# A change to a kernel

A Trainium2 kernel in raw Bass. Each change is traced through the code before it is run; then its result is given, and at the end why.

## The inputs

The reference program's inputs, by name, type and shape:

~~~text
L0_attn_x: float32 [2, 2048, 128]
L0_attn_time_decay: float32 [128]
L0_attn_time_first: float32 [128]
L0_attn_time_shift: float32 [1, 1, 128]
L0_attn_Wk: float32 [128, 128]
L0_attn_Wv: float32 [128, 128]
L0_attn_Wr: float32 [128, 128]
L0_attn_Wck: float32 [512, 128]
L0_attn_Wcv: float32 [128, 512]
L0_attn_Wcr: float32 [128, 128]
L0_attn_ln1_w: float32 [128]
L0_attn_ln1_b: float32 [128]
L0_attn_ln2_w: float32 [128]
L0_attn_ln2_b: float32 [128]
L0_ffn_w1_w: float32 [512, 128]
L0_ffn_w1_s: float32 [512]
L0_ffn_w2_w: float32 [512, 128]
L0_ffn_w2_s: float32 [512]
L0_ffn_h1_w: float32 [512, 512]
L0_ffn_h1_s: float32 [512]
L0_ffn_h2_w: float32 [512, 512]
L0_ffn_h2_s: float32 [512]
L0_ffn_w3_w: float32 [128, 512]
L0_ffn_w3_s: float32 [128]
L1_attn_W_in: float32 [128, 512]
L1_attn_conv_w: float32 [4, 1, 256]
L1_attn_conv_b: float32 [256]
L1_attn_W_x: float32 [256, 96]
L1_attn_W_dt: float32 [64, 256]
L1_attn_b_dt: float32 [256]
L1_attn_A_log: float32 [256, 16]
L1_attn_D: float32 [256]
L1_attn_W_out: float32 [256, 128]
L1_ffn_gate_w: float32 [128, 8]
L1_ffn_gate_b: float32 [8]
L1_ffn_w1: float32 [8, 128, 512]
L1_ffn_w3: float32 [8, 128, 512]
L1_ffn_w2: float32 [8, 512, 128]
~~~

## The kernel

This version passes the check below. Parts that the changes do not touch are left out, as marked.

~~~python
from contextlib import ExitStack, contextmanager
import concourse.bass as bass
from concourse import mybir
F32 = mybir.dt.float32
BF16 = mybir.dt.bfloat16
F16 = mybir.dt.float16
ALU = mybir.AluOpType
ACT = mybir.ActivationFunctionType
AX = mybir.AxisListType
P = 128
B = 2
T = 2048
# ... lines 13 to 15 left out
FC = FFN // P
# ... lines 17 to 23 left out
WS = 64.0
# ... lines 25 to 38 left out
def build(nc, xT, vecs, att_w, cv_w, tern_w, hid_w, w3_w, ssm_w, dt_w, moe_w13, moe_w2, gate_w, consts, selectors, iota_c, outT,
          last_phase=4):
    ctx = ExitStack()
    with ctx:
        def sb(name, shape, dt=F32, scope=ctx):
            return scope.enter_context(nc.sbuf_tensor(name, shape, dt))
        def sem(name):
            return ctx.enter_context(nc.semaphore(name))
# ... lines 47 to 122 left out
def semaphores_of_phase(nc, prefix, names):
    sems = {n: nc.alloc_semaphore(name=prefix + n) for n in names}
    yield sems
    nc.clear_and_free_semaphores(list(sems.values()))
    nc.all_engine_barrier()
def phase_time_mix(nc, G):
    vec, X, XA, G2, col, ds = G.vec, G.X, G.XA, G.G2, G.col, G.ds
    mem = ExitStack()
    with mem:
        def sb(name, shape, dt=F32):
            return mem.enter_context(nc.sbuf_tensor(name, shape, dt))
# ... lines 134 to 154 left out
        names = ("carry_init centred squared variance logs rstd xn ln1 tsg mixed keys gates_in values maxima steps argA argB "
                 "factors sums logsum dist argC argD decays vweight gate bv numer diff blend shift gated added "
                 "centred2 squared2 variance2 log2 rstd2 scaled2 carried carried_sums").split()
        S = mem.enter_context(semaphores_of_phase(nc, "tm_", names))
# ... lines 159 to 178 left out
        def _(pe):
# ... lines 180 to 211 left out
            def values(t):
                for b in range(B):
                    if t == 0:
                        pe.wait_ge(S["logs"], 2 * at(1, b))
                    else:
                        pe.wait_ge(S["diff"], at(t - 1, b))
                    nc.tensor.matmul(V[b][:], G.attw[:, 1, :], mix[:, b, :], start=True, stop=True)\
                      .then_inc(S["values"], 1)
# ... lines 220 to 242 left out
            values(0)
            for t in range(NT):
# ... lines 245 to 255 left out
                if t + 1 < NT:
                    values(t + 1)
# ... lines 258 to 260 left out
        def _(act):
# ... lines 262 to 310 left out
            def gate(t):
                for b in range(B):
                    act.wait_ge(S["gates_in"], at(t, b))
                    if t >= 2:
                        act.wait_ge(S["gated"], at(t - 2, b))
# ... lines 316 to 340 left out
        def _(pool):
            for t in range(NT):
                for b in range(B):
                    pool.wait_ge(S["shift"], at(t, b))
                    pool.wait_ge(S["gate"], at(t, b))
                    nc.gpsimd.tensor_tensor(o[:, b, :], o[:, b, :], rs[:, t % 2, b, :], ALU.mult).then_inc(S["gated"], 1)
                    pool.wait_ge(S["gated"], at(t, b))
# ... lines 348 to 350 left out
        def _(dve):
# ... lines 352 to 357 left out
            nc.vector.tensor_tensor(G.ts_m_b, col("time_shift"), col("ln1_b"), ALU.subtract).then_inc(S["carry_init"], 1)
# ... lines 359 to 379 left out
            def shift_and_mix(t):
                for b in range(B):
                    dve.wait_ge(S["ln1"], at(t, b))
                    if t >= 1:
                        dve.wait_ge(S["values"], at(t - 1, b))
                        dve.wait_ge(S["gates_in"], at(t - 1, b))
                    nc.vector.tensor_scalar(tsg[:, b, :], run[:, b, 0, 0:N], col("time_shift"), col("ln1_b"),
                                            ALU.mult, ALU.subtract).then_inc(S["tsg"], 1)
                for b in range(B):
                    dve.wait_ge(S["tsg"], at(t, b))
                    nc.vector.scalar_tensor_tensor(out=mix[:, b, :], in0=run[:, b, 0, 1:N + 1], scalar=G.one_p_ts,
                                                   in1=tsg[:, b, :], op0=ALU.mult,
                                                   op1=ALU.subtract).then_inc(S["mixed"], 1)
# ... lines 393 to 397 left out
            def steps(t):
                for b in range(B):
                    dve.wait_ge(S["maxima"], at(t, b))
                    nc.vector.tensor_tensor(xx[:, b, :], K[b][:], run[:, b, 1, 0:N], ALU.subtract).then_inc(S["steps"], 1)
# ... lines 402 to 419 left out
            def distances(t):
                for b in range(B):
# ... lines 422 to 424 left out
                    nc.vector.tensor_tensor(dd[:, b, :], lns[:, b, :], xx[:, b, :], ALU.subtract).then_inc(S["dist"], 1)
# ... lines 426 to 430 left out
            def weigh_values(t):
                for b in range(B):
                    dve.wait_ge(S["decays"], at(t, b))
                    dve.wait_ge(S["values"], at(t, b))
# ... lines 435 to 440 left out
            def blend(t):
                for b in range(B):
# ... lines 443 to 445 left out
                    nc.vector.tensor_tensor(o[:, b, :], V[b][:], run[:, b, 3, 0:N], ALU.subtract).then_inc(S["diff"], 1)
# ... lines 447 to 486 left out
def phase_ffn(nc, G):
# ... lines 488 to 491 left out
    with mem:
        def sb(name, shape, dt=F32):
            return mem.enter_context(nc.sbuf_tensor(name, shape, dt))
# ... lines 495 to 522 left out
        w3_hi = sb("w3_hi2", [P, FC * P], F16)
        w3_lo = sb("w3_lo2", [P, FC * P], F16)
        M = [mem.enter_context(nc.psum_tensor(f"pM2_{b}", [P, N], F32)) for b in range(B)]
        Y = [mem.enter_context(nc.psum_tensor(f"pY2_{b}", [P, N], F32)) for b in range(B)]
# ... lines 527 to 532 left out
        names = ("scaled_w3 centred_w3 w3_high w3_low scales w_high w_low tsg mixed mix_high mix_low keys relus squares "
                 "keys_high keys_low gate_in gate values gated residual "
                 "centredA squaredA varianceA logA rstdA scaledA addedA "
                 "centredB squaredB varianceB logB rstdB normedB z_high z_low "
                 "up silus hidden hidden_high hidden_low up1 gelu1 gelu1_high gelu1_low up2 gelu2 gelu2_high gelu2_low "
                 "down squaredC varianceC logC rstdC scaledC addedC diag spread taps halo").split()
        S = mem.enter_context(semaphores_of_phase(nc, "ffn_", names))
        block = mem.enter_context(nc.Block())
        def at(t, b):
            return t * B + (b + 1)
        def nth(t, b, f):
            return t * (B * FC) + (b * FC + f + 1)
        GROUPS = 2 * B * FC
        BANK = (0, 1, 2, 0, 1, 2, 0, 1, 2, 3, 0, 1, 2, 3, 0, 1)
        def group(g):
            return g // (B * FC), (g // FC) % B, g % FC
        def group_before(g):
            return max((i for i in range(g) if BANK[i] == BANK[g]), default=None)
        KEYS_AFTER = {0: ((0, 0),), 1: ((0, 1), (0, 2)), 2: ((0, 3),), 3: ((1, 0),), 4: ((1, 1),), 5: ((1, 2),), 6: ((1, 3),)}
        def key_bank(b, f):
            return Y[1] if (b, f) == (0, 2) else R[3]
        def key(b, f):
            return (b * FC + f) % KEYS
        @block.tensor
        def _(pe):
            def product(out, w_hi, w_lo, x_hi, x_lo, start, stop):
                nc.tensor.matmul(out, w_hi, x_hi, start=start, stop=False)
                nc.tensor.matmul(out, w_hi, x_lo, start=False, stop=False)
                return nc.tensor.matmul(out, w_lo, x_hi, start=False, stop=stop)
            pe.wait_ge(G.ffn_loaded, 64)
            pe.wait_ge(S["scaled_w3"], 1)
            for f in range(FC):
                last = nc.tensor.matmul(Y[0][:, f * P:(f + 1) * P], G.w3w[:, f * P:(f + 1) * P], G.centre,
                                        start=True, stop=True)
            last.then_inc(S["centred_w3"], 1)
            def key_product(t, b, f, bank):
                pe.wait_ge(S["mix_low"], at(t, b))
                product(bank[:], att_hi[:, 1 + f, :], att_lo[:, 1 + f, :], mix_hi[:, b, :], mix_lo[:, b, :],
                        True, True).then_inc(S["keys"], 1)
            def gate(t, b):
                product(M[b][:], att_hi[:, 0, :], att_lo[:, 0, :], mix_hi[:, b, :], mix_lo[:, b, :],
                        True, True).then_inc(S["gate_in"], 1)
            def values(t, b):
                for f in range(FC):
                    pe.wait_ge(S["keys_low"], nth(t, b, f))
                    last = product(Y[b][:], cv_hi[:, f, :], cv_lo[:, f, :], K_hi[:, key(b, f), :], K_lo[:, key(b, f), :],
                                   f == 0, f == FC - 1)
                last.then_inc(S["values"], 1)
            def centre_A(t, b):
                pe.wait_ge(S["residual"], at(t, b))
                nc.tensor.matmul(M[b][:], G.centre, z[:, b, :], start=True, stop=True).then_inc(S["centredA"], 1)
            def variance_A(t, b):
                pe.wait_ge(S["squaredA"], at(t, b))
                nc.tensor.matmul(Y[b][:], G.ones, sq[:, b, :], start=True, stop=True).then_inc(S["varianceA"], 1)
            def centre_B(t, b):
                pe.wait_ge(S["addedA"], at(t, b))
                nc.tensor.matmul(M[b][:], G.centre, X[:, b, ds(t)], start=True, stop=True).then_inc(S["centredB"], 1)
            def variance_B(t, b):
                pe.wait_ge(S["squaredB"], at(t, b))
                nc.tensor.matmul(Y[b][:], G.ones, sq[:, b, :], start=True, stop=True).then_inc(S["varianceB"], 1)
            def variance_C(t, b):
                pe.wait_ge(S["squaredC"], at(t, b))
                nc.tensor.matmul(Y[b][:], G.ones, sq[:, b, :], start=True, stop=True).then_inc(S["varianceC"], 1)
            def head():
                pe.wait_ge(S["w_low"], ATT)
                for b in range(B):
                    for f in range(FC):
# ... lines 600 to 618 stand in the diff
                    if (b, f) == (0, 2):
                        if not first:
                            pe.wait_ge(S["logC"], at(t - 2, 1))
                    elif (b, f) == (0, 0):
                        pe.wait_ge(S["hidden"], nth(t - 1, B - 1, FC - 1))
                    else:
                        pe.wait_ge(S["squares"], nth(t, b, f) - (2 if (b, f) == (0, 3) else 1))
                    key_product(t, b, f, key_bank(b, f))
                if g in (2, 3):
                    if not first:
                        pe.wait_ge(S["scaledC"], at(t - 2, g - 2))
                    gate(t, g - 2)
                if g == 4:
                    values(t, 0)
                if g == 5:
                    centre_A(t, 0)
                if g == 6:
                    variance_A(t, 0)
                if g == 8:
                    centre_B(t, 0)
                    values(t, 1)
                if g == 9:
                    centre_A(t, 1)
                if g == 10:
                    variance_B(t, 0)
                    variance_A(t, 1)
                if g == 13:
                    centre_B(t, 1)
                if g == 14:
                    variance_B(t, 1)
            def body(t, first, last_):
                pe.wait_ge(S["w_low"], TERN)
                for b in range(B):
                    pe.wait_ge(S["z_low"], at(t, b))
                    for f in range(FC):
                        i = b * FC + f
                        if i >= 2:
                            pe.wait_ge(S["hidden"], t * (B * FC) + (i - 1))
                        elif first:
                            pe.wait_ge(S["squares"], B * FC)
                        else:
                            pe.wait_ge(S["gelu2"], t * (B * FC))
                        for w in range(2):
                            last = product(R[2 * (i % 2) + w][:], tern_hi[:, w, f * P:(f + 1) * P],
                                           tern_lo[:, w, f * P:(f + 1) * P], z_hi[:, b, :], z_lo[:, b, :], True, True)
                        last.then_inc(S["up"], 1)
                        if i == 1 and not first:
                            for c in range(B):
                                variance_C(t - 1, c)
                pe.wait_ge(S["w_low"], ALL)
                for g in range(GROUPS):
                    layer, b, o = group(g)
                    hi, lo, ready, up = ((A_hi, A_lo, S["hidden_low"], S["up1"]), (B_hi, B_lo, S["gelu1_low"], S["up2"]))[layer]
                    g_before = group_before(g)
                    if g_before is not None:
                        pe.wait_ge((S["gelu1"], S["gelu2"])[g_before // (B * FC)],
                                   t * (B * FC) + (g_before % (B * FC) + 1))
                    elif BANK[g] < 3:
                        pe.wait_ge(S["hidden"], nth(t, B - 1, FC - 2 + BANK[g] // 2))
                    elif not last_:
                        pe.wait_ge(S["squares"], nth(t + 1, B - 1, FC - 1))
                    for k in range(FC):
# ... lines 681 to 686 left out
                    if not last_:
                        head_after(t + 1, g, first)
                for b in range(B):
                    if not last_:
                        pe.wait_ge(S["normedB"], at(t + 1, b))
                    elif not first:
                        pe.wait_ge(S["scaledC"], at(t - 1, b))
                    for k in range(FC):
                        pe.wait_ge(S["gelu2_low"], nth(t, b, k))
                        last = product(M[b][:], w3_hi[:, k * P:(k + 1) * P], w3_lo[:, k * P:(k + 1) * P],
                                       A_hi[:, b, k, :], A_lo[:, b, k, :], k == 0, k == FC - 1)
                    last.then_inc(S["down"], 1)
            head()
# ... lines 700 to 702 left out
            body(NT - 1, False, True)
            pe.wait_ge(S["gelu2"], NT * B * FC)
            nc.tensor.matmul(R[0][:], G.centre, X[:, 0, 0:N], start=True, stop=True).then_inc(G.ssm["centred"], 1)
            for c in range(CB):
                pe.wait_ge(S["diag"], c + 1)
                nc.tensor.matmul(R[1 + c][:], G.ones, stage[:, c, :], start=True, stop=True).then_inc(S["spread"], 1)
            pe.wait_ge(G.ssm["squared"], 1)
            nc.tensor.matmul(R[3][:], G.ones, z[:, 0, :], start=True, stop=True).then_inc(G.ssm["variance"], 1)
            for b in range(B):
                variance_C(NT - 1, b)
            pe.wait_ge(G.ssm["normed"], 1)
            pe.wait_ge(S["taps"], CB)
            for c in range(CB):
                nc.tensor.matmul(R[1 + c][:], G.win[:, (CB + c) * P:(CB + c + 1) * P], G.xn3[:, TAPS - 1:],
                                 start=True, stop=True).then_inc(G.ssm["projected"], 1)
            pe.wait_ge(G.ssm["logs"], 1)
            for c in range(CB):
                for k in range(TAPS):
                    last = nc.tensor.matmul(R[3 - 3 * c][:], G.convw[:, c, k, :], G.xn3[:, k:k + N],
                                            start=k == 0, stop=k == TAPS - 1)
                last.then_inc(G.ssm["conv"], 1)
        @block.scalar
        def _(act):
            def square(b, src, done, ready, count, scale=1.0):
                act.wait_ge(ready, count)
                nc.scalar.activation(sq[:, b, :], src[:], ACT.Square, scale=scale).then_inc(done, 1)
            def inverse_root(b, src, variance, log, done, count):
                act.wait_ge(variance, count)
                nc.scalar.activation(lnv[:, b, :], src[:], ACT.Ln, bias=G.eps_c).then_inc(log, 1)
                act.wait_ge(log, count)
                nc.scalar.activation(rstd[:, b, :], lnv[:, b, :], ACT.Exp, scale=-0.5).then_inc(done, 1)
            def weights_high(i):
                w, hi, _ = weights[i]
                nc.scalar.activation(hi, w, ACT.Copy, scale=WS).then_inc(S["w_high"], 1)
            def key_relu(t, b, f, bank):
                i = b * FC + f
                act.wait_ge(S["keys"], nth(t, b, f))
                if i >= 2:
                    act.wait_ge(S["squares"], t * (B * FC) + (i - 1))
                nc.scalar.activation(relu[:, i % 2, :], bank[:], ACT.Relu, scale=KS / (WS * WS)).then_inc(S["relus"], 1)
            def gate(t, b):
                act.wait_ge(S["gate_in"], at(t, b))
                nc.scalar.activation(rc[:, b, :], M[b][:], ACT.Tanh, scale=0.5 / WS).then_inc(S["gate"], 1)
            def square_A(t, b):
                square(b, M[b], S["squaredA"], S["centredA"], at(t, b))
            def square_B(t, b):
                square(b, M[b], S["squaredB"], S["centredB"], at(t, b))
            def square_C(t, b):
                square(b, M[b], S["squaredC"], S["down"], at(t, b), 1.0 / (WS * G2S))
            def inverse_root_A(t, b):
                inverse_root(b, Y[b], S["varianceA"], S["logA"], S["rstdA"], at(t, b))
            def inverse_root_B(t, b):
                inverse_root(b, Y[b], S["varianceB"], S["logB"], S["rstdB"], at(t, b))
            def inverse_root_C(t, b):
                inverse_root(b, Y[b], S["varianceC"], S["logC"], S["rstdC"], at(t, b))
            def head():
                act.wait_ge(G.ffn_loaded, 64)
                weights_high(0)
                act.wait_ge(S["centred_w3"], 1)
                nc.scalar.activation(w3_hi[:, :], Y[0][:], ACT.Copy, scale=WS).then_inc(S["w3_high"], 1)
                weights_high(1)
                act.preload_act_table_set("gelu_and_others")
# ... lines 765 to 783 stand in the diff
                    key_relu(t, b, f, key_bank(b, f))
                if g in (2, 3):
                    gate(t, g - 2)
                if g == 5:
                    square_A(t, 0)
                if g == 6:
                    act.preload_act_table_set("natural_log_exp_and_others")
                    inverse_root_A(t, 0)
                    act.preload_act_table_set("gelu_and_others")
                if g == 8:
                    square_B(t, 0)
                if g == 9:
                    square_A(t, 1)
                if g == 10:
                    act.preload_act_table_set("natural_log_exp_and_others")
                    inverse_root_B(t, 0)
                    inverse_root_A(t, 1)
                    act.preload_act_table_set("gelu_and_others")
                if g == 13:
                    square_B(t, 1)
                if g == 14:
                    act.preload_act_table_set("natural_log_exp_and_others")
                    inverse_root_B(t, 1)
                    act.preload_act_table_set("gelu_and_others")
            def body(t, first, last_):
                if not first:
                    for b in range(B):
                        square_C(t - 1, b)
                for b in range(B):
                    for f in range(FC):
                        i = b * FC + f
                        act.wait_ge(S["up"], nth(t, b, f))
                        if i >= 2:
                            act.wait_ge(S["hidden"], t * (B * FC) + (i - 1))
                        nc.scalar.activation(silu[:, i % 2, :], R[2 * (i % 2)][:], ACT.Silu,
                                             scale=col("w1_s", f)).then_inc(S["silus"], 1)
                if not first:
                    act.preload_act_table_set("natural_log_exp_and_others")
                    for b in range(B):
                        inverse_root_C(t - 1, b)
                act.preload_act_table_set("gelu_and_others")
                for g in range(GROUPS):
                    layer, b, o = group(g)
                    scales, up, done, low_before, low = (
                        ("h1_s", S["up1"], S["gelu1"], S["hidden_low"], S["gelu1_low"]),
                        ("h2_s", S["up2"], S["gelu2"], S["gelu1_low"], S["gelu2_low"]))[layer]
                    act.wait_ge(up, nth(t, b, o))
                    act.wait_ge(low if b else low_before, nth(t, b - 1 if b else B - 1, o))
                    nc.scalar.activation(stage[:, o, :], R[BANK[g]][:], ACT.Gelu, scale=col(scales, o)).then_inc(done, 1)
                    if not last_:
                        head_after(t + 1, g)
            head()
            body(0, True, False)
            with act.Fori(1, NT - 1) as t:
                body(t, False, False)
            body(NT - 1, False, True)
            act.preload_act_table_set("natural_log_exp_and_others")
            for b in range(B):
                square_C(NT - 1, b)
            act.wait_ge(G.ssm["centred"], 1)
            nc.scalar.activation(z[:, 0, :], R[0][:], ACT.Square).then_inc(G.ssm["squared"], 1)
            act.wait_ge(G.ssm["variance"], 1)
            nc.scalar.activation(mix[:, 0, :], R[3][:], ACT.Ln, bias=G.eps_c).then_inc(G.ssm["logs"], 1)
            act.wait_ge(G.ssm["logs"], 1)
            nc.scalar.activation(mix[:, 0, :], mix[:, 0, :], ACT.Exp, scale=-0.5).then_inc(G.ssm["rstd"], 1)
            for b in range(B):
                inverse_root_C(NT - 1, b)
            for c in range(CB):
                act.wait_ge(G.ssm["projected"], c + 1)
                nc.scalar.activation(G.sgate3[:, c, :], R[1 + c][:], ACT.Silu).then_inc(G.ssm["gates"], 1)
            act.wait_ge(G.ssm["conv"], 1)
            nc.scalar.activation(G.h3[:, 0, :], R[3][:], ACT.Silu, bias=col("conv_b", 0)).then_inc(G.ssm["parked"], CB)
            act.wait_ge(G.ssm["conv"], 2)
            nc.scalar.activation(G.h3[:, 1, :], R[0][:], ACT.Silu, bias=col("conv_b", 1)).then_inc(G.ssm["h"], 1)
            act.preload_act_table_set("natural_log_exp_and_others")
        @block.gpsimd
        def _(pool):
            def mix_low(t, b):
                pool.wait_ge(S["mix_high"], at(t, b))
                nc.gpsimd.tensor_tensor(mix_lo[:, b, :], mix[:, b, :], mix_hi[:, b, :], ALU.subtract)\
                  .then_inc(S["mix_low"], 1)
            def keys_low(t, b):
                for f in range(FC):
                    pool.wait_ge(S["keys_high"], nth(t, b, f))
                    nc.gpsimd.tensor_tensor(K_lo[:, key(b, f), :], kstage[:, f % 2, :], K_hi[:, key(b, f), :], ALU.subtract)\
                      .then_inc(S["keys_low"], 1)
            def hidden_low(t, b):
                for f in range(FC):
                    pool.wait_ge(S["hidden_high"], nth(t, b, f))
                    nc.gpsimd.tensor_tensor(A_lo[:, b, f, :], stage[:, f, :], A_hi[:, b, f, :], ALU.subtract)\
                      .then_inc(S["hidden_low"], 1)
# ... lines 875 to 885 stand in the diff
                for b in range(B):
                    hidden_low(t, b)
                for b in range(B):
                    keys_low(t + 1, b)
                for b in range(B):
                    z_low(t + 1, b)
            for b in range(B):
                hidden_low(NT - 1, b)
        @block.vector
        def _(dve):
            def weights_low(i):
                w, hi, lo = weights[i]
                dve.wait_ge(S["w_high"], i + 1)
                nc.vector.scalar_tensor_tensor(out=lo, in0=w, scalar=WS, in1=hi, op0=ALU.mult, op1=ALU.subtract)\
                  .then_inc(S["w_low"], 1)
            def scale(b, src, ready, done, count, dst, factor=1.0):
                dve.wait_ge(ready, count)
                nc.vector.scalar_tensor_tensor(out=dst, in0=src[:], scalar=factor, in1=rstd[:, b, :],
                                               op0=ALU.mult, op1=ALU.mult).then_inc(done, 1)
# ... lines 905 to 921 stand in the diff
                i = b * FC + f
                dve.wait_ge(S["relus"], nth(t, b, f))
                if not isinstance(t, int) or t or i >= 2:
                    dve.wait_ge(S["keys_low"], nth(t, b, f) - 2)
                nc.vector.tensor_tensor(kstage[:, i % 2, :], bank[:], relu[:, i % 2, :], ALU.mult).then_inc(S["squares"], 1)
            def key_high(t, b, f):
                dve.wait_ge(S["squares"], nth(t, b, f))
                if b * FC + f >= KEYS:
                    dve.wait_ge(S["values"], at(t, 0))
                nc.vector.tensor_scalar(K_hi[:, key(b, f), :], kstage[:, f % 2, :], 1.0, None, ALU.mult)\
                  .then_inc(S["keys_high"], 1)
            def gated(t, b):
                dve.wait_ge(S["values"], at(t, b))
                dve.wait_ge(S["gate"], at(t, b))
                nc.vector.scalar_tensor_tensor(out=rc[:, b, :], in0=rc[:, b, :], scalar=1.0, in1=Y[b][:],
                                               op0=ALU.add, op1=ALU.mult).then_inc(S["gated"], 1)
            def residual(t, b):
                dve.wait_ge(S["gated"], at(t, b))
                nc.vector.scalar_tensor_tensor(out=z[:, b, :], in0=rc[:, b, :], scalar=0.5 / (WS * KS),
                                               in1=XA[:, b, ds(t)], op0=ALU.mult, op1=ALU.add).then_inc(S["residual"], 1)
            def scale_A(t, b):
                scale(b, M[b], S["rstdA"], S["scaledA"], at(t, b), scaled[:, b, :])
            def add_A(t, b):
                add_residual(t, b, S["scaledA"], S["addedA"])
            def normalise_B(t, b):
                scale(b, M[b], S["rstdB"], S["normedB"], at(t, b), z[:, b, :])
            def z_high(t, b):
                dve.wait_ge(S["normedB"], at(t, b))
                nc.vector.tensor_copy(z_hi[:, b, :], z[:, b, :]).then_inc(S["z_high"], 1)
            def scale_C(t, b):
                scale(b, M[b], S["rstdC"], S["scaledC"], at(t, b), scaled[:, b, :], 1.0 / (WS * G2S))
            def add_C(t, b):
                add_residual(t, b, S["scaledC"], S["addedC"])
# ... lines 955 to 991 stand in the diff
                    gated(t, 0)
                    residual(t, 0)
                if g == 6:
                    scale_A(t, 0)
                    add_A(t, 0)
                if g == 8:
                    gated(t, 1)
                    residual(t, 1)
                if g == 10:
                    normalise_B(t, 0)
                    scale_A(t, 1)
                    z_high(t, 0)
                    add_A(t, 1)
                if g == 14:
                    normalise_B(t, 1)
# ... lines 1007 to 1013 stand in the diff
                        dve.wait_ge(S["silus"], nth(t, b, f))
                        if b:
                            dve.wait_ge(S["hidden_low"], nth(t, 0, f))
                        elif not first:
                            dve.wait_ge(S["gelu2_low"], nth(t - 1, B - 1, f))
                        nc.vector.scalar_tensor_tensor(out=stage[:, f, :], in0=R[2 * (i % 2) + 1][:],
                                                       scalar=col("w2_s", f), in1=silu[:, i % 2, :],
                                                       op0=ALU.mult, op1=ALU.mult).then_inc(S["hidden"], 1)
                    if i:
                        b, f = (i - 1) // FC, (i - 1) % FC
# ... lines 1024 to 1030 stand in the diff
                        add_C(t - 1, b)
                for g in range(GROUPS):
                    layer, b, o = group(g)
                    staged, high, low, hi, lo, factor = ((S["gelu1"], S["gelu1_high"], S["gelu1_low"], B_hi, B_lo, G1S),
                                                         (S["gelu2"], S["gelu2_high"], S["gelu2_low"], A_hi, A_lo, G2S))[layer]
                    dve.wait_ge(staged, nth(t, b, o))
                    nc.vector.tensor_scalar(hi[:, b, o, :], stage[:, o, :], factor, None, ALU.mult).then_inc(high, 1)
                    keys_ = () if last_ else KEYS_AFTER.get(g, ())
                    for kb, kf in keys_:
                        key_square(t + 1, kb, kf, key_bank(kb, kf))
                    dve.wait_ge(high, nth(t, b, o))
                    nc.vector.scalar_tensor_tensor(out=lo[:, b, o, :], in0=stage[:, o, :], scalar=factor,
                                                   in1=hi[:, b, o, :], op0=ALU.mult, op1=ALU.subtract).then_inc(low, 1)
                    for kb, kf in keys_:
                        key_high(t + 1, kb, kf)
                    if not last_:
                        head_after(t + 1, g)
            head()
            body(0, True, False)
            with dve.Fori(1, NT - 1) as t:
                body(t, False, False)
            body(NT - 1, False, True)
            dve.wait_ge(G.ssm_loaded, 48)
            dve.wait_ge(S["gelu2_low"], NT * B * FC)
            for c in range(CB):
                for k in range(TAPS):
                    last = nc.vector.tensor_scalar(stage[:, c, k * P:(k + 1) * P], G.ident, col("conv_w", k * CB + c),
                                                   None, ALU.mult)
                last.then_inc(S["diag"], 1)
            nc.vector.memset(G.xn3[:, 0:TAPS - 1], 0.0).then_inc(S["halo"], 1)
            for c in range(CB):
                dve.wait_ge(S["spread"], c + 1)
                nc.vector.scalar_tensor_tensor(out=G.convw[:, c, :, :], in0=R[1 + c][:].rearrange("p (k m) -> p k m", k=TAPS),
                                               scalar=float(P),
                                               in1=G.win[:, c * P:(c + 1) * P].unsqueeze(1).to_broadcast([P, TAPS, P]),
                                               op0=ALU.mult, op1=ALU.mult).then_inc(S["taps"], 1)
            dve.wait_ge(S["halo"], 1)
            dve.wait_ge(G.ssm["rstd"], 1)
            nc.vector.tensor_tensor(G.xn3[:, TAPS - 1:], R[0][:], mix[:, 0, :], ALU.mult).then_inc(G.ssm["normed"], 1)
            for b in range(B):
                scale_C(NT - 1, b)
            for b in range(B):
                add_C(NT - 1, b)
def tiles(engine, body):
    for b in range(B):
        body(0, b)
    with engine.Fori(1, NT - 1) as t:
        for b in range(B):
            body(t, b)
    for b in range(B):
        body(NT - 1, b)
def is_first(t, b):
    return isinstance(t, int) and t == 0 and b == 0
def is_start(t):
    return isinstance(t, int) and t == 0
def is_last(t, b):
    return isinstance(t, int) and t == NT - 1 and b == B - 1
def before(t, b):
    return (t, b - 1) if b else (t - 1, B - 1)
def after(t, b):
    return (t, b + 1) if b < B - 1 else (t + 1, 0)
def wait_past(engine, semaphore, count):
    if not isinstance(count, int) or count > 0:
        engine.wait_ge(semaphore, count)
def phase_ssm(nc, G):
# ... lines 1096 to 1100 left out
    with mem:
        def sb(name, shape, dt=F32):
            return mem.enter_context(nc.sbuf_tensor(name, shape, dt))
# ... lines 1104 to 1128 left out
        S = G.ssm
# ... lines 1130 to 1259 left out
        def _(act):
# ... lines 1261 to 1337 left out
            def split_weights(t, b, k):
                act.wait_ge(S[f"w_in{k}"], at(t, b) * 16)
                nc.scalar.activation(G.moe_hi[:, piece(t, b, k), :].rearrange("p a m -> p (a m)"), raw[:, k, :], ACT.Copy,
                                     scale=WS).then_inc(S["w_high"], 1)
                nc.scalar.activation(raw[:, k, :], raw[:, k, :], ACT.Copy, scale=WS).then_inc(S["w_scaled"], 1)
# ... lines 1343 to 1361 left out
        def _(pool):
            def prep(t, b, step):
                if step == 0:
                    pool.wait_ge(S["whole"], at(t, b))
                    nc.gpsimd.tensor_tensor(rest[:, b, :], rest[:, b, :], split[:, b, :], ALU.subtract)\
                      .then_inc(S["rest1"], 1)
                elif step == 1:
                    pool.wait_ge(S["split2"], at(t, b))
                    nc.gpsimd.tensor_tensor(split[0:BC, b, :], rest[0:BC, b, :], split[0:BC, b, :], ALU.subtract)\
# ... lines 1371 to 1406 left out
            def split_weights(t, b, k):
                pool.wait_ge(S["w_scaled"], 2 * at(t, b) - 1 + k)
                nc.gpsimd.tensor_tensor(G.moe_lo[:, piece(t, b, k), :].rearrange("p a m -> p (a m)"), raw[:, k, :],
                                        G.moe_hi[:, piece(t, b, k), :].rearrange("p a m -> p (a m)"), ALU.subtract)\
# ... lines 1411 to 1415 left out
        def _(dve):
# ... lines 1417 to 1473 left out
            for c in range(CB):
                last = nc.vector.tensor_scalar(G.wout[:, c, :], G.wout[:, c, :], wsum[:, c:c + 1], None, ALU.subtract)
            last.then_inc(S["wcentred"], 1)
            dve.wait_ge(S["whole"], 1)
            nc.vector.tensor_tensor(rest[:, 0, :], rest[:, 0, :], split[:, 0, :], ALU.subtract).then_inc(S["rest1"], 1)
# ... lines 1479 to 1481 left out
            nc.vector.tensor_tensor(split[0:BC, 0, :], rest[0:BC, 0, :], split[0:BC, 0, :], ALU.subtract)\
# ... lines 1483 to 1495 left out
def phase_moe(nc, G):
# ... lines 1497 to 1500 left out
    CHUNKS = GROUPS * TC
# ... lines 1502 to 1512 left out
    with mem:
        def sb(name, shape, dt=F32):
            return mem.enter_context(nc.sbuf_tensor(name, shape, dt))
# ... lines 1516 to 1538 left out
        first = sb("first4", [P, CHUNKS])
# ... lines 1540 to 1591 left out
        Y = mem.enter_context(nc.psum_tensor("pY4", [P, 2, N], F32))
# ... lines 1593 to 1596 left out
        listed = Y[:, 0, 0:2 * COLS]
# ... lines 1598 to 1604 left out
        S = mem.enter_context(semaphores_of_phase(nc, "moe_", names))
# ... lines 1606 to 1628 left out
        def _(pe):
# ... lines 1630 to 1638 left out
            def variance(i):
# ... lines 1640 to 1642 left out
                nc.tensor.matmul(Y[:, i % 2, :], G.ones, sq[:, i % 2, :], start=True, stop=True)\
# ... lines 1644 to 1715 left out
            def down(n, e):
# ... lines 1717 to 1720 left out
                for h in range(2):
                    m = slice((2 * u + h) * P, (2 * u + h + 1) * P)
                    w_hi, w_lo = of_expert(w2_hi, e, m), of_expert(w2_lo, e, m)
                    for r in range(2):
                        out = Y[:, i % 2, r * P:(r + 1) * P]
# ... lines 1726 to 1755 left out
        def _(act):
# ... lines 1757 to 1761 left out
            def inverse_root(i):
                act.wait_ge(S["variance"], i + 1)
                nc.scalar.activation(lnv[:, i % 2, :], Y[:, i % 2, :], ACT.Ln, bias=G.eps_c).then_inc(S["logs"], 1)
# ... lines 1765 to 1805 left out
            def put_y(i):
# ... lines 1807 to 1809 left out
                nc.scalar.activation(y[:, i % YR, :, :].rearrange("p r d -> p (r d)"), Y[:, i % 2, 0:2 * P], ACT.Copy,
                                     scale=1.0 / WS).then_inc(S["y_out"], 1)
            for n in range(UNITS):
# ... lines 1813 to 1816 left out
                nc.scalar.activation(silu[:, u, :], R1[:, u, :], ACT.Silu, scale=1.0 / WS).then_inc(S["silus"], 1)
# ... lines 1818 to 1844 left out
        def _(pool):
# ... lines 1846 to 1848 left out
            for i in range(GROUPS):
# ... lines 1850 to 1852 left out
                nc.gpsimd.tensor_tensor(xn_lo[:, i % 2, :], xn[:, i % 2, :], xn_hi[:, i % 2, :], ALU.subtract)\
# ... lines 1854 to 1892 left out
        def _(dve):
# ... lines 1894 to 1943 left out
            nc.vector.tensor_reduce(first[:, :], last_expert(equal[:, :, :]), AX.X, ALU.max).then_inc(S["first1"], 1)
            dve.wait_ge(S["first1"], 1)
            nc.vector.tensor_tensor(picks[:, 0, :, :], rev_all, over_experts(first[:, :]), ALU.is_equal)\
# ... lines 1947 to 1953 left out
            nc.vector.tensor_tensor(gap[:, :], best[:, 1, :], best[:, 0, :], ALU.subtract).then_inc(S["gap"], 1)
# ... lines 1955 to 1959 left out
            nc.vector.tensor_reduce(first[:, :], last_expert(equal[:, :, :]), AX.X, ALU.max).then_inc(S["first2"], 1)
            dve.wait_ge(S["first2"], 1)
            nc.vector.tensor_tensor(picks[:, 1, :, :], rev_all, over_experts(first[:, :]), ALU.is_equal)\
# ... lines 1963 to 1982 left out
            nc.vector.tensor_tensor(tiles_from[:, :], tiles_to[:, :], tiles_of[:, :], ALU.subtract)\
# ... lines 1984 to 2052 left out
            def hid_low_part(n):
# ... lines 2054 to 2056 left out
                nc.vector.tensor_tensor(hid_lo[:, n % HR, :], hid[:, n % HR, :], hid_hi[:, n % HR, :], ALU.subtract)\
                  .then_inc(S["hid_low"], 1)
            take_x(0)
            for n in range(UNITS):
# ... lines 2061 to 2064 left out
                nc.vector.scalar_tensor_tensor(out=hid[:, n % HR, :], in0=R3[:, u, :], scalar=1.0 / WS,
# ... lines 2066 to 2158 left out
~~~

## The check

Each version is built for the chip and then run in the instruction-level simulator with its race detector on. The run must end, and the outputs must be finite and agree with the reference within bounds. A version can fail by a data race, a semaphore race, a deadlock, NaN or inf, wrong values, a read of memory that it has not written, or a refusal by the build. The simulator fills memory that was never written with NaN and refuses most reads of bytes that still belong to an earlier tile.

## Change 1, to the kernel above

~~~diff
--- before.py
+++ after.py
@@ -600,19 +600,17 @@
                         if b:
                             pe.wait_ge(S["squares"], nth(0, b - 1, f))
                         key_product(0, b, f, R[f])
-                for b in range(B):
                     gate(0, b)
                 pe.wait_ge(S["w_low"], CV)
                 pe.wait_ge(S["w3_low"], 1)
-                for b in range(B):
-                    values(0, b)
-                for b in range(B):
-                    centre_A(0, b)
-                for b in range(B):
-                    variance_A(0, b)
+                values(0, 0)
+                centre_A(0, 0)
+                values(0, 1)
+                variance_A(0, 0)
+                centre_A(0, 1)
+                variance_A(0, 1)
                 for b in range(B):
                     centre_B(0, b)
-                for b in range(B):
                     variance_B(0, b)
             def head_after(t, g, first):
                 for b, f in KEYS_AFTER.get(g, ()):
@@ -765,19 +763,19 @@
                 for b in range(B):
                     for f in range(FC):
                         key_relu(0, b, f, R[f])
-                for b in range(B):
                     gate(0, b)
                 act.preload_act_table_set("natural_log_exp_and_others")
-                for i in (2, 3, 4):
-                    weights_high(i)
-                for b in range(B):
-                    square_A(0, b)
-                for b in range(B):
-                    inverse_root_A(0, b)
-                for b in range(B):
-                    square_B(0, b)
-                for b in range(B):
-                    inverse_root_B(0, b)
+                weights_high(2)
+                square_A(0, 0)
+                inverse_root_A(0, 0)
+                weights_high(3)
+                square_A(0, 1)
+                inverse_root_A(0, 1)
+                square_B(0, 0)
+                inverse_root_B(0, 0)
+                weights_high(4)
+                square_B(0, 1)
+                inverse_root_B(0, 1)
                 act.wait_ge(S["scales"], 1)
             def head_after(t, g):
                 for b, f in KEYS_AFTER.get(g, ()):
@@ -875,11 +873,9 @@
             def z_low(t, b):
                 pool.wait_ge(S["z_high"], at(t, b))
                 nc.gpsimd.tensor_tensor(z_lo[:, b, :], z[:, b, :], z_hi[:, b, :], ALU.subtract).then_inc(S["z_low"], 1)
-            def head(t):
-                for step in (mix_low, keys_low, z_low):
-                    for b in range(B):
-                        step(t, b)
-            head(0)
+            for step in (mix_low, keys_low, z_low):
+                for b in range(B):
+                    step(0, b)
             with pool.Fori(0, NT - 1) as t:
                 for b in range(B):
                     mix_low(t + 1, b)
@@ -905,17 +901,17 @@
             def add_residual(t, b, scaled_, added):
                 dve.wait_ge(scaled_, at(t, b))
                 nc.vector.tensor_tensor(X[:, b, ds(t)], X[:, b, ds(t)], scaled[:, b, :], ALU.add).then_inc(added, 1)
-            def mixing(t):
+            def mixing(t, rows_):
                 if not isinstance(t, int) or t:
                     dve.wait_ge(S["keys"], nth(t - 1, B - 1, FC - 1))
-                for b in range(B):
+                for b in rows_:
                     nc.vector.tensor_scalar(tsg[:, b, :], G2[:, b, ds(t)], col("time_shift"), col("ln2_b"),
                                             ALU.mult, ALU.add).then_inc(S["tsg"], 1)
-                for b in range(B):
+                for b in rows_:
                     dve.wait_ge(S["tsg"], at(t, b))
                     nc.vector.scalar_tensor_tensor(out=mix[:, b, :], in0=G2[:, b, ds(t, 1)], scalar=G.one_m_ts,
                                                    in1=tsg[:, b, :], op0=ALU.mult, op1=ALU.add).then_inc(S["mixed"], 1)
-                for b in range(B):
+                for b in rows_:
                     dve.wait_ge(S["mixed"], at(t, b))
                     nc.vector.tensor_copy(mix_hi[:, b, :], mix[:, b, :]).then_inc(S["mix_high"], 1)
             def key_square(t, b, f, bank):
@@ -955,37 +951,39 @@
             def head():
                 dve.wait_ge(G.ffn_loaded, 64)
                 nc.vector.tensor_scalar(G.w3w[:, :], G.w3w[:, :], col("w3_s"), None, ALU.mult).then_inc(S["scaled_w3"], 1)
-                mixing(0)
+                mixing(0, (0,))
                 weights_low(0)
+                mixing(0, (1,))
                 weights_low(1)
-                dve.wait_ge(S["w3_high"], 1)
-                nc.vector.scalar_tensor_tensor(out=w3_lo[:, :], in0=Y[0][:], scalar=WS, in1=w3_hi[:, :],
-                                               op0=ALU.mult, op1=ALU.subtract).then_inc(S["w3_low"], 1)
                 for i in range(B * FC):
                     key_square(0, i // FC, i % FC, R[i % FC])
                     if i:
                         key_high(0, (i - 1) // FC, (i - 1) % FC)
+                    if i == FC:
+                        dve.wait_ge(S["w3_high"], 1)
+                        nc.vector.scalar_tensor_tensor(out=w3_lo[:, :], in0=Y[0][:], scalar=WS, in1=w3_hi[:, :],
+                                                       op0=ALU.mult, op1=ALU.subtract).then_inc(S["w3_low"], 1)
                 key_high(0, B - 1, FC - 1)
                 for name, factor in (("w1_s", 1 / WS), ("w2_s", HS / WS), ("h1_s", 1 / (WS * HS)), ("h2_s", 1 / (WS * G1S))):
                     first = VECS[name]
                     last = nc.vector.tensor_scalar(vec[:, first:first + FC], vec[:, first:first + FC], factor, None, ALU.mult)
                 last.then_inc(S["scales"], 1)
-                for b in range(B):
-                    gated(0, b)
-                for b in range(B):
-                    residual(0, b)
+                gated(0, 0)
+                residual(0, 0)
                 weights_low(2)
+                gated(0, 1)
+                residual(0, 1)
+                scale_A(0, 0)
+                add_A(0, 0)
                 weights_low(3)
-                for b in range(B):
-                    scale_A(0, b)
-                for b in range(B):
-                    add_A(0, b)
+                scale_A(0, 1)
+                add_A(0, 1)
+                normalise_B(0, 0)
+                z_high(0, 0)
                 weights_low(4)
-                mixing(1)
-                for b in range(B):
-                    normalise_B(0, b)
-                for b in range(B):
-                    z_high(0, b)
+                mixing(1, (0,))
+                normalise_B(0, 1)
+                z_high(0, 1)
                 dve.wait_ge(S["scales"], 1)
             def head_after(t, g):
                 if g == 4:
@@ -1007,7 +1005,7 @@
                     z_high(t, 1)
             def body(t, first, last_):
                 if not first and not last_:
-                    mixing(t + 1)
+                    mixing(t + 1, range(B))
                 for i in range(B * FC + 1):
                     if i < B * FC:
                         b, f = i // FC, i % FC
@@ -1024,7 +1022,9 @@
                         dve.wait_ge(S["hidden"], nth(t, b, f))
                         nc.vector.tensor_scalar(A_hi[:, b, f, :], stage[:, f, :], 1.0, None, ALU.mult)\
                           .then_inc(S["hidden_high"], 1)
-                if not first:
+                if first:
+                    mixing(1, (1,))
+                else:
                     for b in range(B):
                         scale_C(t - 1, b)
                     for b in range(B):
~~~

### Trace

1. Hunks in order.
 - PE head: gate(0,b) moves inside the row loop (M[b]). values, centre_A, variance_A, centre_B and variance_B are interleaved by row (Y[b], M[b]; semaphores values, centredA, varianceA, centredB, varianceB).
 - Scalar head: gate(0,b) moves inside the row loop. weights_high(2), (3), (4) are spread between the square and root steps (w_high, sq, lnv, rstd).
 - Pool: head(t) is unrolled to a loop at t=0, same order.
 - Vector: mixing gains rows_ (tsg, mix, mix_hi; semaphores tsg, mixed, mix_high).
 - Vector head: mixing(0) is split by row, w3_low moves into the key loop after i == FC, and the tail is interleaved. mixing(1) becomes mixing(1, (0,)).
 - Vector body: `mixing(t + 1, range(B))` for middle tiles, and `mixing(1, (1,))` after the hidden loop when first.

2. PE head. Does gate(0,0) read ready operands? key_product(0,0,f) has already waited mix_low >= 1, and w_low >= ATT stands at the top. M[0] has no earlier user in this phase's printed code. Scalar gate(0,0) waits gate_in >= 1, which PE issues after four key products that wait on nothing from row 1. Closed.

3. Does centre_A(0,0) overwrite M[0] while tanh reads it? It waits residual >= 1. residual waits gated >= 1, and gated waits gate >= 1, the tanh's own increment. variance_A(0,0) writes Y[0], whose reader gated(0,0) is behind the same residual wait. Row 1 has the same chain with counts of 2. No overlap on M or Y here.

4. centre_B(0,0) waits addedA >= 1, so scale_A(0,0) has read M[0]. variance_B(0,0) waits squaredB >= 1. The scalar engine issues square_B(0,0) after inverse_root_A(0,0), whose Exp waits logA >= 1, so the Ln read of Y[0] is complete. square_B(0,0) waits centredB >= 1, which follows addedA and scaledA, so neither it nor inverse_root_B(0,0) rewrites rstd[:,0] before scale_A(0,0) has read it. These are ordered.

5. Does w3_low inside the loop starve PE? At i = 4 DVE issues key_square(4), key_high(3), then waits w3_high >= 1, then increments w3_low. PE's values(0,0) waits w3_low >= 1 after all eight key products. Product 5, (1,0), needs squares >= 1, and product 8 needs squares >= 4. The value of KEYS is in left-out lines. If it is 4, key_high(4) at i = 5 waits values >= 1, and w3_low is already issued by then. If it is larger, the wait comes later still. Y[0] is read by scalar, then by DVE after w3_high, then written by PE after w3_low.

6. Could the interleaved weights cycle? DVE weights_low(2) waits w_high >= 3, and scalar issues weights_high(2) right after gate(0,1). weights_low(3) waits w_high >= 4, which scalar issues after inverse_root_A(0,0). That needs varianceA >= 1, and PE reaches it after values(0,1), which needs only keys_low. weights_low(4) waits w_high >= 5, behind inverse_root_B(0,0). That needs varianceB >= 1, hence centredB and addedA of row 0 and varianceA of row 1, all issued earlier on DVE and PE. The head does not cycle here.

7. Counts of mix_high, with `return t * B + (b + 1)`. mixing(0,(0,)) brings it to 1, mixing(0,(1,)) to 2 and mixing(1,(0,)) to 3. The wait inside mixing(1,(0,)) is tsg >= at(1,0) = 3, which is met. Its keys >= nth(0,1,3) = 8 is met by PE's head. After the whole DVE head, mix_high = 3. The old head ended with both rows of tile 1 mixed, at 4.

8. Who needs mix_high = 4, and when? Pool after its preamble enters `with pool.Fori(0, NT - 1) as t:`. At t = 0 it runs mix_low(1,0), which waits mix_high >= 3 and passes. It then runs mix_low(1,1), `pool.wait_ge(S["mix_high"], at(t, b))`, with at(1,1) = 4. Only after that comes `for b in range(B): hidden_low(t, b)`. The wait holds the pool's instruction stream, so no hidden_low(0,·) is issued until mix_high reaches 4.

9. Where is the fourth increment? Only mixing increments mix_high, and the fourth is in `if first: mixing(1, (1,))`, after `for i in range(B * FC + 1)` in DVE body(0). Can that loop finish without hidden_low?
 - i = 0..3 are b = 0. With first true, neither hidden_low nor gelu2_low is waited, so silus 1..4 and hidden 1..4 pass. At i = 1..3 A_hi is written for the preceding f.
 - i = 4 is b = 1, f = 0. `dve.wait_ge(S["silus"], nth(t, b, f))` needs 5, and that is reachable: PE's i = 4 waits hidden >= 3, scalar's i = 4 waits hidden >= 3.
 - Then `if b: dve.wait_ge(S["hidden_low"], nth(t, 0, f))` requires hidden_low >= nth(0,0,0) = 1.

10. hidden_low is incremented only by pool's hidden_low step. Pool is at mix_high >= 4 with mix_high at 3. DVE is at hidden_low >= 1 with hidden_low at 0, and the instruction that would raise mix_high stands later in DVE's own stream. Could pool have issued hidden_low(0,·) in its preamble? The preamble steps are mix_low, keys_low and z_low only. Neither side can advance, on any schedule.

11. Middle tiles: body(t) with t >= 1 runs mixing(t+1, range(B)) before its hidden loop, so pool's mix_low(t+1,1) is served first. Last tile: pool runs hidden_low(NT-1,·) without a mix_low. Only tile 0 has the inversion, but it comes first. The data side of mixing(1,(1,)) is sound: keys >= 8 implies mix_low(0,1) finished, and gate(0,1)'s read of mix_hi ended before DVE's wait on gate >= 2.

12. Weighing: the reordered head has its PSUM and SBUF reuses covered by waits in what is printed. The split of mixing(1) makes a certain two-engine cycle in tile 0: DVE at hidden_low >= 1, pool at mix_high >= 4. No race was found before it. The forecast is a deadlock in the FFN phase's first body.

Verdict before the run: it deadlocks (chance of passing: 2 in 100).

### Result

The version deadlocked.

~~~text
DeadlockException: Deadlock detected!
simulate(): machine quiescent with 32 timeline(s) still parked — deadlock:
  core 0 I-1043: parked on SemWait { wait: SyncWait { sync_type: semaphore, id: 198, ant_name: Some("ffn_hidden"), wait_mode: sem_ge_imm, wait_value: Some(5), wait_reg: None }, receive_overhead_ns: 29 }
  core 0 I-2329: parked on SemWait { wait: SyncWait { sync_type: semaphore, id: 196, ant_name: Some("ffn_up"), wait_mode: sem_ge_imm, wait_value: Some(7), wait_reg: None }, receive_overhead_ns: 4 }
  core 0 I-2792: parked on SemWait { wait: SyncWait { sync_type: semaphore, id: 169, ant_name: Some("ffn_mix_high"), wait_mode: sem_ge_reg, wait_value: None, wait_reg: Some("Pool_tmp_2789") }, receive_overhead_ns: 35 }
  core 0 I-3002: parked on SemWait { wait: SyncWait { sync_type: semaphore, id: 
~~~

## Trying a fix

Steps 8 to 10 found it: the parked `ffn_mix_high` wait with `Pool_tmp_2789` is the pool's; `ffn_hidden` 5 is PE's and `ffn_up` 7 scalar's, both at i = 6. The message is cut before any DVE entry names its semaphore. `mixing(1, (1,))` must precede DVE's first `hidden_low` wait; i == FC keeps it deferred.

~~~diff
--- before.py
+++ after.py
@@ -1010,4 +1010,6 @@
                     if i < B * FC:
                         b, f = i // FC, i % FC
+                        if first and i == FC:
+                            mixing(1, (1,))
                         dve.wait_ge(S["silus"], nth(t, b, f))
                         if b:
@@ -1023,7 +1025,5 @@
                         nc.vector.tensor_scalar(A_hi[:, b, f, :], stage[:, f, :], 1.0, None, ALU.mult)\
                           .then_inc(S["hidden_high"], 1)
-                if first:
-                    mixing(1, (1,))
-                else:
+                if not first:
                     for b in range(B):
                         scale_C(t - 1, b)
~~~

At i == FC the split's second half needs only `keys` >= 8 and its own counts, so `mix_high` reaches 4 and the pool goes on to `hidden_low`, whose first `hidden_high` came at i = 1. The counts and row order stay unchanged. The remaining risk is a race in the reordered head, or an alias set in left-out lines, that the hang hid; the printed waits cover the reuses, so a pass is likely. Chance of passing: 88 in 100.

The patched version passed the check.

The run confirms the order and, for the check, the reordered head; the patched version was not run on a chip. The patch cures the fault and keeps the head's interleaving and the split, giving up only the mixing's place behind the hidden loop. The cause's "must precede" is too strong: the pool could instead issue `hidden_low(t, b)` before `mix_low(t + 1, b)`, which was not run.

## Why change 1 failed

The rule comes from the code and the message: an engine stopped at a wait never reaches a later increment in its own stream. Before the change, the head's whole `mixing(1)` raised mix_high to 4 ahead of the hidden loop. The Trainium skill's page on debugging hangs lists unsatisfiable semaphore waits as a cause, so a chip would likely hang too (not run).

The trace in hindsight. The forecast was right. Steps 7 to 10 decided it, and they hold.

Step 6 is thin: `values(0, b)` waits only on keys_low in its body, but PE also passes residual 1 and squaredA 1 before variance_A of row 0. It also leaves out PE's `w_low` wait for `CV` ahead of the values. `CV` is set in left-out lines, and that wait must be met by `weights_low(1)`, because DVE issues `weights_low(2)` only after `gated(0, 0)` has waited for those values.

Steps 2 and 5 touch left-out constants, ATT and KEYS; step 5 took a value of 4 as a case. The patched version keeps the interleaved head and so settles the doubts of steps 3 to 6 for the check. Step 11's case for the data was run with the mixing at i == FC, not behind the whole hidden loop.

To carry over. When a producer's step is moved past a wait in its own stream, list what the consumer does after waiting for that step, and check that the producer's wait is not served by any of it, directly or through another engine, first trip included.
